# A change to a kernel

A Trainium2 kernel in raw Bass. Each change is traced through the code before it is run; then its result is given, and at the end why.

## The inputs

From the reference program:

~~~python
kernel_name = 'mk_prb_d1_jaxref_r8_0198f3'
~~~

The reference program's inputs, by name, type and shape:

~~~text
L0_attn_x: float32 [8, 512, 128]
L0_attn_Wq: float32 [128, 128]
L0_attn_bq: float32 [128]
L0_attn_Wk: float32 [128, 128]
L0_attn_bk: float32 [128]
L0_attn_Wv: float32 [128, 128]
L0_attn_bv: float32 [128]
L0_attn_Wo: float32 [128, 128]
L0_attn_bo: float32 [128]
L0_attn_attn_scale: float32 [1]
L0_ffn_Wr: float32 [128, 8]
L0_ffn_W1: float32 [8, 128, 512]
L0_ffn_b1: float32 [8, 512]
L0_ffn_W2: float32 [8, 512, 128]
L0_ffn_b2: float32 [8, 128]
L0_ffn_fw1: float32 [128, 512]
L0_ffn_fb1: float32 [512]
L0_ffn_fw2: float32 [512, 128]
L0_ffn_fb2: float32 [128]
~~~

## The kernel

This version passes the check below. Parts that the changes do not touch are left out, as marked.

~~~python
from contextlib import ExitStack
import concourse.bass as bass
from concourse import mybir
ALU = mybir.AluOpType
ACT = mybir.ActivationFunctionType
AX = mybir.AxisListType
F32 = mybir.dt.float32
BF16 = mybir.dt.bfloat16
I32 = mybir.dt.int32
P = 128
B, T = 8, 512
TOK = B * T
# ... lines 13 to 15 left out
G = 4
W = 32
CHUNK = 64
F = 512
FC = F // P
E, TOPK = 8, 2
CAP = max(int(1.25 * (1024 * TOPK / E)), 4)
SLOTS = E * CAP
ST = [(0, P), (P, P), (2 * P, CAP - 2 * P)]
# ... lines 25 to 30 left out
SROWS = QROWS + 2
# ... lines 32 to 43 left out
def moe_attention_kernel(nc, x, Wq, bq, Wk, bk, Wv, bv, Wo, bo, attn_scale,
# ... lines 45 to 54 left out
    with ctx:
        def sb(name, shape, dt=F32, c=ctx):
            return c.enter_context(nc.sbuf_tensor(name, shape, dt))
        def banks(name, n, c, dt=F32):
            return c.enter_context(nc.psum_tensor(name, [P, n, 512], dt))
# ... lines 60 to 65 left out
        ident = sb("ident", [P, P])
# ... lines 67 to 74 left out
        NBR = E * FC + FC + 2
# ... lines 76 to 87 left out
        fw2_s = sb("fw2_s", [P, FC, P], c=c1)
        hfb = sb("hfb", [P, FC, T], c=c1)
# ... lines 90 to 122 left out
        pt = banks("pt", 1, c1)
        pq = banks("pq", 2, c1)
        pl = banks("pl", 1, c1)
        ph = banks("ph", 2, c1)
        pw = banks("pw", 1, c1)
        py = banks("py", 1, c1)
# ... lines 129 to 171 left out
        s_xtc = sem("xgT_ready")
        s_h2 = sem("expert_h_in_psum")
        s_g2 = sem("expert_gelu_done")
# ... lines 175 to 188 left out
        B1C, FB1C, BQC, BKC = 0, E * FC, E * FC + FC, E * FC + FC + 1
        NG1 = 4
        with c1, nc.Block() as block:
            @block.sync
            def _(sp):
                sp.sem_inc(s_st[0], 1)
                sp.sem_inc(s_st[1], 1)
                for c in range(4):
# ... lines 197 to 199 left out
                    if c == 0:
                        for n, w in enumerate((Wq, Wk, Wv, Wo)):
                            sp.dma_start(wn[:, n, :], w).then_inc(s_wn, 16)
                        sp.dma_start(brows[0:E * FC, :], b1.rearrange("e (c p) -> (e c) p", p=P)).then_inc(s_rows, 16)
                        sp.dma_start(brows[FB1C:FB1C + FC, :], fb1.rearrange("(c p) -> c p", p=P)).then_inc(s_rows, 16)
# ... lines 205 to 216 left out
                for half in range(2):
                    sp.dma_start(xg_d.rearrange("(a p n) c -> a p (n c)", a=2, p=P)[half],
# ... lines 219 to 241 left out
            def _(pool):
                ch = Count(s_c0)
                pool.sem_inc(s_xnc, 1)
                ch.inc(pool.memset(ident[:, :], 0.0))
# ... lines 246 to 252 left out
                pool.affine_select(out=ident[:, :], in_=ident[:, :], compare_op=ALU.not_equal, fill=1.0,
# ... lines 254 to 256 left out
                for lo, base, step, channel, fill in ((CHUNK, -CHUNK, 0, 1, 0.0), (CHUNK, CHUNK, 1, -1, 0.0),
                                                      (0, 0, 1, -1, 0.0), (0, CHUNK - 1, 0, -1, HUGE)):
                    half = keep_min[:, lo:lo + CHUNK]
                    ch.inc(pool.affine_select(out=half, in_=half, compare_op=ALU.is_ge, fill=fill, base=base,
# ... lines 261 to 292 left out
            def _(dve):
# ... lines 294 to 347 left out
                def fallback_out(m):
                    dve.wait_ge(s_y, m + 1)
                    dve.tensor_tensor(yfb_all[:, m * TPB:(m + 1) * TPB, :] if isinstance(m, int)
                                      else yfb_all[:, bass.ds(m * TPB, TPB), :],
                                      py[:, 0, :].rearrange("p (j c) -> p j c", c=P),
# ... lines 353 to 403 left out
                for e in range(E):
# ... lines 405 to 411 left out
                    step(dve.scalar_tensor_tensor(out=ovf[:, :], in0=rank[:, :], scalar=float(CAP),
                                                  in1=elig[:, a, :], op0=ALU.is_gt, op1=ALU.mult))
                    step(dve.tensor_tensor(fb, fb, ovf[:, :], ALU.max))
                    step(dve.tensor_scalar(slotk[:, :, e], rank[:, :], float(e * CAP - 1), None, ALU.add))
# ... lines 416 to 426 left out
            def _(act):
                act.wait_ge(s_wt, 1)
                act.activation(wT[:, :, :], pq[:, 0, :].rearrange("p (w c) -> p w c", c=P), ACT.Copy).then_inc(s_wtc, 1)
                act.wait_ge(s_wt, 2)
                act.activation(bT[:, :], pl[:, 0, 0:NBR], ACT.Copy).then_inc(s_wtc, 1)
                for c, bank in enumerate((pq[:, 1, :], ph[:, 0, :], ph[:, 1, :])):
                    act.wait_ge(s_wt, 3 + c)
                    n = min(512, NBC - c * 512)
                    act.activation(bc[:, c * 512:c * 512 + n], bank[:, 0:n], ACT.Copy).then_inc(s_wtc, 1)
                act.sem_inc(s_g, 1)
                act.wait_ge(s_wtc, 5)
                act.sem_inc(s_wtc, 1)
                with act.Fori(0, B // 2) as i:
                    for k in range(2):
                        n = 2 * i + k
                        act.wait_ge(s_tr, n + 2)
                        act.wait_ge(s_st[k], 48 * i + 1)
                        act.activation(xnT[:, k, :], pt[:, 0, :], ACT.Copy).then_inc(s_xnT, 1)
                        for m in range(2):
                            act.wait_ge(s_qs, 2 * n + m + 2)
                            act.activation(parts[:, k, m, 0, :], qs[:, m, :], ACT.Copy).then_inc(s_p1, 1)
                        for m in range(2):
                            act.wait_ge(s_r1, 2 * n + m + 1)
                            act.activation(parts[:, k, m, 1, :], rem[:, m, :], ACT.Copy).then_inc(s_p2, 1)
                        for c in range(FC):
                            act.wait_ge(s_h, FC * n + c + 1)
                            act.activation(hfb[:, c, :], ph[:, c % 2, :], ACT.Gelu,
                                           bias=bT[:, FB1C + c:FB1C + c + 1]).then_inc(s_g, 1)
                act.wait_ge(s_z, 1)
                act.activation(pr[:, :, :], tmp[:, :, :], ACT.Exp).then_inc(s_e, 1)
            @block.tensor
            def _(pe):
                pe.sem_inc(s_tr, 1)
                pe.wait_ge(s_const, 6)
                pe.wait_ge(s_wn, 64)
                for w in range(4):
                    mm = pe.transpose(pq[:, 0, w * P:(w + 1) * P], wn[:, w, :], ident[:, :])
                mm.then_inc(s_wt, 1)
                pe.wait_ge(s_rows, 16 * 9)
                pe.transpose(pl[:, 0, 0:NBR], brows[:, :], ident[0:NBR, 0:NBR]).then_inc(s_wt, 1)
                for c, bank in enumerate((pq[:, 1, :], ph[:, 0, :], ph[:, 1, :])):
                    n = min(512, NBC - c * 512)
                    pe.matmul(bank[:, 0:n], ones_row[:, :], bcrow[:, c * 512:c * 512 + n],
                              start=True, stop=True).then_inc(s_wt, 1)
                pe.wait_ge(s_wl, 16)
                pe.wait_ge(s_wtc, NG1 + 2)
                pe.wait_ge(b_w, 32)
                def fb_first(n, k):
                    for c in range(FC):
                        pe.wait_ge(s_g, FC * n + max(c - 1, 0) + 1)
                        pe.matmul(ph[:, c % 2, :], fw1_s[:, c * P:(c + 1) * P], xnT[:, k % 2, :],
                                  start=True, stop=True).then_inc(s_h, 1)
                def fb_second(m, tiles):
                    if 0 in tiles:
                        pe.wait_ge(s_g, FC * m + FC + 1)
                        pe.wait_ge(s_yc, m + 1)
                    for t in tiles:
                        for c in range(FC):
                            mm = pe.matmul(py[:, 0, t * P:(t + 1) * P], hfb[:, c, t * P:(t + 1) * P],
                                           fw2_s[:, c, :], start=(c == 0), stop=(c == FC - 1))
                    if TPB - 1 in tiles:
                        mm.then_inc(s_y, 1)
                def batch(n, k, first=False):
                    pe.wait_ge(s_xn, n + 1)
                    for j in range(TPB):
                        mm = pe.transpose(pt[:, 0, j * P:(j + 1) * P], xn_s[:, k % 2, j, :], ident[:, :])
                    mm.then_inc(s_tr, 1)
                    if not first:
                        fb_second(n - 1, (0, 1))
                    pe.wait_ge(s_xnT, n + 1)
                    pe.wait_ge(s_qs, 2 * n + 1)
                    for m in range(2):
                        pe.matmul(pq[:, m, :], wT[:, m, :], xnT[:, k % 2, :], start=True, stop=True).then_inc(s_qk, 1)
                    pe.wait_ge(s_lc, n + 1)
                    for j in range(TPB):
                        mm = pe.matmul(pl[:, 0, j * E:(j + 1) * E], xnT[:, k % 2, j * P:(j + 1) * P], wr_s[:, :],
                                       start=True, stop=True)
                    mm.then_inc(s_lg, 1)
                    if not first:
                        fb_second(n - 1, (2, 3))
                    fb_first(n, k)
                batch(0, 0, first=True)
                with pe.Fori(0, B // 2 - 1) as i:
                    for k in (1, 2):
                        batch(2 * i + k, k)
                batch(B - 1, 1)
                fb_second(B - 1, range(TPB))
                for e in range(E):
                    a = e % 2
                    pe.wait_ge(s_el, e + 1)
                    pe.matmul(pw[:, 0, 0:NT], ones_bf[:, :], escan[:, a, :], start=True, stop=False)
# ... lines 518 to 523 stand in the diff
        w2_s = sb("w2_s", [P, 2, FC, P], c=cm)
        xg_s = sb("xg_s", [P, 2, 3, P], c=cm)
        xgT = sb("xgT", [P, 2, CAP], c=cm)
        y_s = sb("y_s", [P, 2, 3, P], c=cm)
        hide = sb("hide", [P, P], BF16, c=cm)
        ident_bf = sb("ident_bf", [P, P], BF16, c=cm)
        blkmax = sb("blkmax", [P, 2, H * 10], c=cm)
        cp = sb("cp", [P, 2, 8, P], BF16, c=cm)
        half = sb("half", [P, 2, HS, 8, P // 2], BF16, c=cm)
        quarter = sb("quarter", [P, HS, 8, P // 4], BF16, c=cm)
        eighth = sb("eighth", [P, HS, 8, P // 8], BF16, c=cm)
# ... lines 535 to 544 stand in the diff
        b_cp = sem("b_odd_slot_copied")
        b_h = sem("b_odd_slot_halved")
        b_q = sem("b_odd_maxima_steps")
        b_n = sem("b_negated_maxima")
        b_hi = sem("b_shift_high")
        b_sh = sem("b_shift_ready")
        b_t = sem("b_shift_in_psum")
        b_tc = sem("b_shiftT_ready")
        b_st = [sem(f"b_shift_stored{i}") for i in range(2)]
        def slot_pieces(s):
            out, at = [], 0
            for h in range(H):
                for qt in range(TPB):
                    done, n = 0, TPB - qt
                    while done < n:
                        g = at // 8
                        m = min(n - done, 4 - at % 4)
                        if g == s:
                            out.append((h, qt, qt + done, m, at % 8))
                        at += m
                        done += m
            return out
        with cm, nc.Block() as block:
            @block.sync
            def _(sp):
                def next_qk(p, k):
                    sp.wait_ge(b_s, p * NS + NS)
                    sp.sem_inc(s_pass, 1)
                    load_qk(sp, B - 1 - p, 1 - k, b_ld[1 - k])
                HB = B // 4
                with sp.Fori(1, HB) as i:
                    for k in range(2):
                        next_qk(2 * i + k, k)
                sp.wait_ge(s_sc, 16 * TOPK * NT)
                with sp.Fori(0, HB) as i:
                    for k in range(2):
                        next_qk(B // 2 + 2 * i + k, k)
                        for j in range(2):
                            e = 2 * (2 * i + k) + j
                            sp.wait_ge(s_y2, e + 1)
                            sp.sem_inc(s_pass, 1)
                            sp.dma_start(w1_s[:, j, :], W1.rearrange("e d f -> (e d) f")[bass.ds(e * P, P), :]).then_inc(s_we[j], 16)
                            sp.dma_start(w2_s[:, j, :, :],
                                         W2.rearrange("e f d -> (e f) d")[bass.ds(e * F, F), :].rearrange("(c p) n -> p c n", p=P)).then_inc(s_we[j], 16)
                            sp.dma_start(xg_s[:, j, 0:2, :],
                                         xg_d[bass.ds(e * CAP, 2 * P), :].rearrange("(s p) c -> p s c", p=P)).then_inc(s_we[j], 16)
                            sp.dma_start(xg_s[0:CAP - 2 * P, j, 2, :],
                                         xg_d[bass.ds(e * CAP + 2 * P, CAP - 2 * P), :]).then_inc(s_we[j], 16)
            @block.gpsimd
            def _(pool):
                ch = Count(s_c1)
                pool.sem_inc(s_yst, 2)
                ch.inc(pool.memset(hide[:, :], 0.0))
                ch.inc(pool.memset(ident_bf[:, :], 0.0))
                ch.wait(pool)
                pool.affine_select(out=ident_bf[:, :], in_=ident_bf[:, :], compare_op=ALU.not_equal, fill=1.0,
                                   base=0, pattern=[[-1, P]], channel_multiplier=1).then_inc(b_c, 1)
                for lo, base, step, channel, fill in ((0, 0, -1, 1, MASKED), (0, CHUNK - 1, 0, -1, MASKED),
                                                      (CHUNK, -CHUNK, -1, 1, MASKED), (CHUNK, -CHUNK, 0, 1, 0.0)):
                    half = hide[:, lo:lo + CHUNK]
                    ch.inc(pool.affine_select(out=half, in_=half, compare_op=ALU.is_ge, fill=fill, base=base,
                                              pattern=[[step, CHUNK]], channel_multiplier=channel))
                    ch.wait(pool)
                pool.sem_inc(b_c, 1)
                for t in range(NT):
                    for a in range(TOPK):
                        pool.indirect_dma_start(
                            out=xg_d[:, :], out_offset=bass.IndirectOffsetOnAxis(ap=idx[:, a, t:t + 1], axis=0),
                            in_=xn_all[:, t, :], in_offset=None,
                            bounds_check=SLOTS - 1, oob_is_err=False).then_inc(s_sc, 16)
                with pool.Fori(0, E // 2) as i:
                    for k in range(2):
                        e = 2 * i + k
                        pool.wait_ge(s_y2c, e + 2)
                        pool.dma_start(y_d[bass.ds(e * CAP, 2 * P), :].rearrange("(s p) c -> p s c", p=P),
                                       y_s[:, k, 0:2, :]).then_inc(s_ys[k], 16)
                        pool.dma_start(y_d[bass.ds(e * CAP + 2 * P, CAP - 2 * P), :],
                                       y_s[0:CAP - 2 * P, k, 2, :]).then_inc(s_ys[k], 16)
                        pool.wait_ge(s_ys[k], 32 * i + 32)
# ... lines 624 to 630 stand in the diff
                dve.sem_inc(s_y2c, 1)
                def odd_maxima(n, k, h, step):
                    dve.wait_ge(b_q, 3 * (2 * n + h) + step + 1)
                    if step == 0:
                        dve.wait_ge(b_h, 2 * HS * n + HS * (h + 1) + 2)
                        dve.tensor_tensor(quarter[:, :, :, :], half[:, h, :, :, 0:P // 4], half[:, h, :, :, P // 4:],
                                          ALU.max).then_inc(b_q, 1)
                    elif step == 1:
                        dve.tensor_tensor(eighth[:, :, :, :], quarter[:, :, :, 0:P // 8], quarter[:, :, :, P // 8:],
                                          ALU.max).then_inc(b_q, 1)
# ... lines 641 to 666 stand in the diff
                        ins = dve.tensor_reduce(negm[:, :, qt], v[:, :, at:at + TPB - qt], AX.X, ALU.max, negate=True)
                        at += TPB - qt
                        ins.then_inc(b_n, 1)
                    dve.wait_ge(b_n, TPB * n + TPB)
                    dve.wait_ge(b_t, n + 1)
                    dve.tensor_copy(shift[:, 0, :, :], negm[:, :, :]).then_inc(b_hi, 1)
                    dve.wait_ge(b_hi, n + 1)
                    dve.tensor_tensor(shift[:, 1, :, :], negm[:, :, :], shift[:, 0, :, :], ALU.subtract).then_inc(b_sh, 1)
                def expert_out(e, j):
                    dve.wait_ge(s_y2, e + 3)
                    dve.wait_ge(s_yst, e + 1)
                    dve.tensor_tensor(y_s[:, j, 0:2, :], py[:, 0, 0:2 * P].rearrange("p (s c) -> p s c", c=P),
                                      bc[:, bass.ds(e * P, P)].unsqueeze(1).to_broadcast([P, 2, P]), ALU.add)
                    dve.tensor_tensor(y_s[0:CAP - 2 * P, j, 2, :], py[0:CAP - 2 * P, 0, 2 * P:3 * P],
                                      bc[0:CAP - 2 * P, bass.ds(e * P, P)], ALU.add).then_inc(s_y2c, 1)
                with dve.Fori(0, B // 4) as i:
                    for k in range(2):
                        n = 2 * i + k
                        maxima(n, k, {})
                with dve.Fori(0, B // 4) as i:
                    for k in range(2):
                        n = 2 * i + k
                        maxima(B // 2 + n, k, {10: lambda: expert_out(2 * n, 0)})
                        expert_out(2 * n + 1, 1)
            @block.scalar
            def _(act):
                act.sem_inc(b_tc, 1)
                act.sem_inc(b_cp, 1)
                act.sem_inc(s_g2, 1)
                act.sem_inc(b_st[0], 1)
# ... lines 697 to 713 stand in the diff
                        n = 2 * i + k
                        for s in range(1, NS, 2):
                            copy_odd(n, s)
                        act.wait_ge(b_st[k], 16 * i + 1)
                        shift_rows(n, k, i)
                with act.Fori(0, B // 4) as i:
                    for k in range(2):
                        n = 2 * i + k
                        for s in range(NS):
                            j, o = s // (NS // 2), s % (NS // 2)
                            if s % 2:
# ... lines 725 to 731 stand in the diff
                        shift_rows(B // 2 + n, k, i)
                for k in range(2):
                    act.wait_ge(b_st[k], 16 * (B // 2) + 1)
            @block.tensor
            def _(pe):
                pe.sem_inc(b_s, 2 * NS)
                pe.sem_inc(b_t, 1)
                pe.sem_inc(s_y2, 2)
                pe.wait_ge(b_c, 2)
                def scores(n, k, s):
# ... lines 742 to 754 stand in the diff
                    mm.then_inc(b_s, 1)
                def batch_maxima(n, k, i, between):
                    pe.wait_ge(b_ld[1 - k], 16 * 18 * (i + 1))
                    for s in range(NS):
                        scores(n, k, s)
                        for piece in between.get(s, ()):
# ... lines 761 to 779 stand in the diff
                        pe.wait_ge(s_g2, FC * e + FC // 2 * (h + 1) + 1)
                        pe.wait_ge(s_y2c, e + 1)
                    s0, n = ST[s]
                    for c in range(FC // 2 * h, FC // 2 * (h + 1)):
                        mm = pe.matmul(py[0:n, 0, s * P:(s + 1) * P], hT[:, j, c, s0:s0 + n],
                                       w2_s[:, j, c, :], start=(c == 0), stop=(c == FC - 1))
                    if s == len(ST) - 1 and h == 1:
                        mm.then_inc(s_y2, 1)
                with pe.Fori(0, B // 4) as i:
                    for k in range(2):
                        n = 2 * i + k
                        batch_maxima(n, k, i, {})
                with pe.Fori(0, B // 4) as i:
                    for k in range(2):
                        n = 2 * i + k
                        between = {}
                        for j in range(2):
                            e, o = 2 * n + j, 10 * j
                            between.setdefault(o, []).append(lambda e=e, j=j: ex_turn(e, j, n))
                            for c in range(FC):
                                between.setdefault(o + 1 + c, []).append(lambda e=e, j=j, c=c: ex_first(e, j, c))
                            for s in range(len(ST)):
                                for h in range(2):
                                    at = min(o + 5 + 2 * s + h, o + 9)
                                    between.setdefault(at, []).append(lambda e=e, j=j, s=s, h=h: ex_second(e, j, s, h))
                        batch_maxima(B // 2 + n, k, i + B // 4, between)
        c12.close()
        c2 = ExitStack()
        pb = sb("pb", [P, RING, UNIT], c=c2)
        o_raw = sb("o_raw", [P, 2, T], c=c2)
        rd = sb("rd", [P, 2, TPB, G], c=c2)
        oq = sb("oq", [P, 2, TPB, H, D], c=c2)
        oT = sb("oT", [P, T], c=c2)
        idx_s = sb("idx_s", [P, 2, TOPK, TPB], I32, c=c2)
        acc = sb("acc", [P, 2, TPB, P], c=c2)
        acc2 = sb("acc2", [P, 2, TPB, P], c=c2)
        res = sb("res", [P, 2, TPB, P], c=c2)
        ps = banks("ps", 4, c2)
        po = banks("po", 2, c2)
        pv = banks("pv", 1, c2)
        px = banks("px", 1, c2)
        a_v = sem("v_in_psum")
        a_vc = sem("v_ready")
        a_s = sem("scores_in_psum")
        a_e = sem("probs_ready")
        a_m = sem("probs_masked")
        a_pv = sem("pv_done")
        a_oc = sem("o_raw_ready")
        a_t = sem("o_transposed")
        a_rd = sem("recip_ready")
        a_oq = sem("o_normalised")
        a_ot = sem("oT_in_psum")
        a_otc = sem("oT_ready")
        a_op = sem("attn_in_psum")
        a_g = [sem(f"gathered{i}") for i in range(2)]
        a_pc = sem("pool_chain")
        a_acc = sem("rest_summed")
        a_res = sem("result_ready")
        a_ost = sem("results_stored")
        a_out = [sem(f"out_stored{i}") for i in range(2)]
        NU = 5
        NGR = H // G
        UB = NU * NGR
        PRE = [(0, g) for g in range(NGR)]
        BODY = [(k, g) for k in (1, 2) for g in range(NGR)]
        LAST = [(1, g) for g in range(NGR)]
        def ring(at):
            k, g, u = at
            return (k * UB + g * NU + u) % RING
        def pieces(u):
            if u < 2:
                return [(2 * u + a, 3, a * 512, 512) for a in range(2)]
            if u < 4:
                return [x for a in range(2) for x in ((2 * (u - 2) + a, 2, a * 512, 384),
                                                       (2 * (u - 2) + a, 0, a * 512 + 384, 128))]
            return [(a, 1, a * 256, 256) for a in range(4)]
        with c2, nc.Block() as block:
            @block.sync
            def _(sp):
                def shifts(n, k):
                    sp.dma_start(qT[QROWS:SROWS, k, :, :],
                                 sh_d.rearrange("b (a r) t -> (b a) (r t)", a=2)[bass.ds(2 * n, 2), :].rearrange("a (h t) -> a h t", h=H)).then_inc(a_ld[k], 16)
                for k in range(2):
                    shifts(k, k)
                with sp.Fori(1, B // 2) as i:
                    for k in range(2):
                        n = 2 * i + k
                        sp.wait_ge(a_s, n * UB + UB)
                        sp.sem_inc(s_pass, 1)
                        sp.wait_ge(a_v, n + 1)
                        sp.sem_inc(s_pass, 1)
                        load_qk(sp, n, k, a_ld[k])
                        shifts(n, k)
                        sp.dma_start(xT2[:, k, :], xnT_d[:, bass.ds(n * T, T)]).then_inc(a_ld[k], 16)
            @block.gpsimd
            def _(pool):
                pool.sem_inc(a_ost, 2)
                STEPS = 8
                def rest(i, k):
                    n, slot = 2 * i + k, k % 2
                    tiles = bass.ds(n * TPB, TPB)
                    ch = Count(a_pc, n * STEPS)
                    def step(ins):
                        ch.inc(ins)
                        ch.wait(pool)
                    def wb(a):
                        return wgt[:, a, tiles].unsqueeze(2).to_broadcast([P, TPB, P])
                    step(pool.tensor_copy(idx_s[:, slot, :, :], idx[:, :, tiles]))
# ... lines 888 to 1010 left out
            def _(pe):
# ... lines 1012 to 1015 left out
                def project_v(i, k):
                    pe.wait_ge(a_res, 2 * i + k + 1)
                    for j in range(TPB):
                        mm = pe.matmul(pv[:, 0, j * P:(j + 1) * P], xT2[:, k % 2, j * P:(j + 1) * P], wT[:, 2, :],
                                       start=True, stop=True)
                    mm.then_inc(a_v, 1)
                def scores(i, k, g, u):
                    pe.wait_ge(a_e, (2 * i + k) * UB + g * NU + u + 1)
                    s = 2 * ((g * NU + u) % 2)
                    for a, kt, c0, nq in pieces(u):
                        h = g * G + a
                        o = ps[:, s + c0 // 512, c0 % 512:c0 % 512 + nq]
                        mm = pe.matmul(o, kT[0:SROWS, k % 2, h, kt * P:(kt + 1) * P], qT[0:SROWS, k % 2, h, 0:nq],
                                       start=(c0 % 512 == 0), stop=True, skip_group_check=True)
                    mm.then_inc(a_s, 1)
                def weighted(i, k, g, kt):
# ... lines 1032 to 1037 left out
                    for u in us:
                        for a, t, c0, nq in pieces(u):
                            if t == kt:
                                mm = pe.matmul(po[W * a:W * (a + 1), g % 2, 0:nq], v_s[:, k % 2, kt, g * G + a, :],
                                               pb[:, ring((k, g, u)), c0:c0 + nq], start=(kt == 3), stop=(kt == 1),
                                               skip_group_check=True)
                        if kt != 2:
                            mm.then_inc(a_pv, 1)
                def transposes(i, k, g):
# ... lines 1047 to 1049 left out
                    for j in range(TPB):
                        mm = pe.transpose(px[:, 0, j * P:(j + 1) * P], o_raw[:, g % 2, j * P:(j + 1) * P], ident[:, :])
                    mm.then_inc(a_t, 1)
                def transpose_out(i, k):
# ... lines 1054 to 1056 left out
                    for j in range(TPB):
                        mm = pe.transpose(pv[:, 0, j * P:(j + 1) * P],
                                          oq[:, k % 2, j, :, :].rearrange("p h d -> p (h d)"), ident[:, :])
                    mm.then_inc(a_ot, 1)
                def project_out(i, k):
                    pe.wait_ge(a_otc, 2 * i + k + 2)
                    for j in range(TPB):
                        mm = pe.matmul(pv[:, 0, j * P:(j + 1) * P], oT[:, j * P:(j + 1) * P], wT[:, 3, :],
                                       start=True, stop=True)
                    mm.then_inc(a_op, 1)
# ... lines 1067 to 1101 left out
def kernel(**inputs):
# ... lines 1103 to 1108 left out
    for name in _INS:
        a = _np.ascontiguousarray(inputs[name])
        arrays[f"in_{name}_dram"] = a
        args.append(nc.dram_tensor(f"in_{name}_dram", a.shape, _mybir.dt.from_np(a.dtype), kind="ExternalInput").ap())
    for i, (shape, dtype) in enumerate(_OUTS):
        dt = _mybir.dt.from_np(_np.dtype(dtype))
        args.append(nc.dram_tensor(f"out_{i}_dram", shape, dt, kind="ExternalOutput").ap())
# ... lines 1116 to 1118 left out
~~~

## The check

Each version is built for the chip and then run in the instruction-level simulator with its race detector on. The run must end, and the outputs must be finite and agree with the reference within bounds. A version can fail by a data race, a semaphore race, a deadlock, NaN or inf, wrong values, a read of memory that it has not written, or a refusal by the build. The simulator fills memory that was never written with NaN and refuses most reads of bytes that still belong to an earlier tile. The race detector takes semaphore waits and drains, with what follows from them, as order. Queue order serves between TensorE's matmuls and transposes, except in the row-tile case below; on another engine it does not order a compute instruction's write after an earlier compute instruction's read, whatever the distance. It also counts as data races, when nothing orders them, two engines on one PSUM bank and 32-partition quadrant, reads included; two matmuls from different row tiles of one tiling mode into one bank and quadrant; and two Pool instructions in which different Q7 cores both read or both write the same 16 partitions, the cores being counted from each operand's start partition. A wait on an engine's compute instruction covers its earlier compute instructions. Most reads of SBUF or PSUM bytes last written under another tensor's name are refused, padding included.

## Change 1, to the kernel above

~~~diff
--- before.py
+++ after.py
@@ -518,6 +518,8 @@
                     pe.matmul(pw[:, 0, 0:NT], after_bf[:, :], elig[:, a, :], start=False, stop=True).then_inc(s_rk, 1)
         NS = H * 10 // 8
         HS = NS // 4
+        def slot_bank(s):
+            return 4 if s % 2 else 2 * (s // 2 % 2)
         cm = ExitStack()
         hT = sb("hT", [P, 2, FC, CAP], c=cm)
         w1_s = sb("w1_s", [P, 2, F], c=cm)
@@ -535,10 +537,10 @@
         negm = sb("negm", [P, H, TPB], c=cm)
         shift = sb("shift", [P, 2, H, TPB], BF16, c=cm)
         shT = sb("shT", [P, 2, P], BF16, c=cm)
-        pm = banks("pm", 4, cm)
-        ph = banks("ph2", 2, cm)
+        pm = banks("pm", 6, cm)
+        ph = banks("ph2", 1, cm)
         py = banks("py2", 1, cm)
-        pt2 = banks("pt2", 1, cm)
+        py_shift = py[:, 0, 3 * P:3 * P + P // 2].bitcast(BF16)
         b_c = sem("b_consts")
         b_s = sem("b_scores_in_psum")
         b_m = sem("b_block_maxima")
@@ -624,7 +626,7 @@
                         pool.sem_inc(s_yst, 1)
             @block.vector
             def _(dve):
-                dve.sem_inc(b_m, 1)
+                dve.sem_inc(b_m, 2)
                 dve.sem_inc(b_q, 1)
                 dve.sem_inc(b_h, 2)
                 dve.sem_inc(b_sh, 1)
@@ -641,26 +643,28 @@
                     else:
                         odd = blkmax[:, k, :].rearrange("p (t o b) -> p t o b", o=2, b=8)[:, HS * h:HS * (h + 1), 1, :]
                         dve.tensor_reduce(odd, eighth[:, :, :, :], AX.X, ALU.max).then_inc(b_q, 1)
+                def halve(n, j):
+                    dve.wait_ge(b_cp, 2 * HS * n + j + 2)
+                    dve.tensor_tensor(half[:, j // HS, j % HS, :, :], cp[:, j % 2, :, 0:P // 2],
+                                      cp[:, j % 2, :, P // 2:], ALU.max).then_inc(b_h, 1)
                 def maxima(n, k, extra):
                     for s in range(NS):
                         if s % 2 == 0:
                             dve.wait_ge(b_s, 2 * NS + n * NS + s + 1)
                             dve.tensor_reduce(blkmax[:, k, s * 8:s * 8 + 8],
-                                              pm[:, 0:2, :].rearrange("p a (b c) -> p (a b) c", c=P),
+                                              pm[:, slot_bank(s):slot_bank(s) + 2, :].rearrange("p a (b c) -> p (a b) c", c=P),
                                               AX.X, ALU.max).then_inc(b_m, 1)
-                        else:
-                            j = s // 2
-                            dve.wait_ge(b_cp, 2 * HS * n + j + 2)
-                            dve.tensor_tensor(half[:, j // HS, j % HS, :, :], cp[:, j % 2, :, 0:P // 2],
-                                              cp[:, j % 2, :, P // 2:], ALU.max).then_inc(b_h, 1)
-                        if s in (11, 13, 15):
-                            odd_maxima(n, k, 0, (s - 11) // 2)
+                            if s >= 2:
+                                halve(n, s // 2 - 1)
+                        if s in (12, 14, 16):
+                            odd_maxima(n, k, 0, (s - 12) // 2)
                         if s in extra:
                             extra[s]()
+                    halve(n, NS // 2 - 1)
                     for step in range(3):
                         odd_maxima(n, k, 1, step)
                     dve.wait_ge(b_q, 6 * n + 7)
-                    dve.wait_ge(b_m, (n + 1) * (NS // 2) + 1)
+                    dve.wait_ge(b_m, (n + 1) * (NS // 2) + 2)
                     dve.wait_ge(b_sh, n + 1)
                     v, at = blkmax[:, k, :].rearrange("p (h b) -> p h b", h=H), 0
                     for qt in range(TPB):
@@ -697,17 +701,17 @@
                 act.sem_inc(b_st[1], 1)
                 def shift_rows(n, k, i):
                     act.wait_ge(b_t, n + 2)
-                    act.activation(shT[:, k, :], pt2[:, 0, 0:P // 2].bitcast(BF16), ACT.Copy).then_inc(b_tc, 1)
+                    act.activation(shT[:, k, :], py_shift, ACT.Copy).then_inc(b_tc, 1)
                     act.wait_ge(b_tc, n + 2)
                     act.dma_start(sh_d.rearrange("b r t -> (b r) t")[bass.ds((B - 1 - n) * P, P), :], shT[:, k, :]).then_inc(b_st[k], 16)
                 def copy_odd(n, s):
                     act.wait_ge(b_s, 2 * NS + n * NS + s + 1)
                     act.wait_ge(b_h, 2 * HS * n + s // 2 + 1)
                     act.activation(cp[:, (s // 2) % 2, :, :],
-                                   pm[:, 2:4, :].rearrange("p a (b c) -> p (a b) c", c=P), ACT.Copy).then_inc(b_cp, 1)
+                                   pm[:, 4:6, :].rearrange("p a (b c) -> p (a b) c", c=P), ACT.Copy).then_inc(b_cp, 1)
                 def gelu(e, j, c):
                     act.wait_ge(s_h2, FC * e + c + 1)
-                    act.activation(hT[:, j, c, :], ph[:, c % 2, 0:CAP], ACT.Gelu,
+                    act.activation(hT[:, j, c, :], ph[:, 0, 0:CAP], ACT.Gelu,
                                    bias=bT[:, bass.ds(B1C + e * FC + c, 1)]).then_inc(s_g2, 1)
                 with act.Fori(0, B // 4) as i:
                     for k in range(2):
@@ -725,7 +729,7 @@
                                 copy_odd(B // 2 + n, s)
                             if o == 0:
                                 act.wait_ge(s_xt, 2 * n + j + 1)
-                                act.activation(xgT[:, j, :], pt2[:, 0, 0:CAP], ACT.Copy).then_inc(s_xtc, 1)
+                                act.activation(xgT[:, j, :], ph[:, 0, 0:CAP], ACT.Copy).then_inc(s_xtc, 1)
                             if 1 <= o <= FC:
                                 gelu(2 * n + j, j, o - 1)
                         act.wait_ge(b_st[k], 16 * (B // 4) + 16 * i + 1)
@@ -742,13 +746,13 @@
                     pe.wait_ge(b_cp if s % 2 else b_m, n * (NS // 2) + s // 2 + 1)
                     fresh = set()
                     for h, qt, kt, m, at in slot_pieces(s):
-                        bank, c0 = 2 * (s % 2) + at // 4, (at % 4) * P
+                        bank, c0 = slot_bank(s) + at // 4, (at % 4) * P
                         pe.matmul(pm[:, bank, c0:c0 + m * P], qT[0:QROWS, 1 - k, h, qt * P:(qt + 1) * P],
                                   kT[0:QROWS, 1 - k, h, kt * P:(kt + m) * P],
                                   start=bank not in fresh, stop=False, skip_group_check=True)
                         fresh.add(bank)
                     for h, qt, kt, m, at in slot_pieces(s):
-                        bank, c0 = 2 * (s % 2) + at // 4, (at % 4) * P
+                        bank, c0 = slot_bank(s) + at // 4, (at % 4) * P
                         if kt == qt:
                             mm = pe.matmul(pm[:, bank, c0:c0 + P], ident_bf[:, :], hide[:, :],
                                            start=False, stop=True, skip_group_check=True)
@@ -761,19 +765,19 @@
                             piece()
                     pe.wait_ge(b_sh, n + 2)
                     pe.wait_ge(b_tc, n + 1)
-                    pe.transpose(pt2[:, 0, 0:P // 2].bitcast(BF16), shift[:, :, :, :].rearrange("p a h q -> p (a h q)"),
+                    pe.transpose(py_shift, shift[:, :, :, :].rearrange("p a h q -> p (a h q)"),
                                  ident_bf[:, :]).then_inc(b_t, 1)
                 def ex_turn(e, j, i):
                     pe.wait_ge(s_we[j], 64 * i + 64)
-                    pe.wait_ge(b_tc, B // 2 + i + 1)
+                    pe.wait_ge(s_g2, FC * e + 1)
                     for s, (s0, n) in enumerate(ST):
-                        mm = pe.transpose(pt2[:, 0, s0:s0 + n], xg_s[0:n, j, s, :], ident[0:n, 0:n])
+                        mm = pe.transpose(ph[:, 0, s0:s0 + n], xg_s[0:n, j, s, :], ident[0:n, 0:n])
                     mm.then_inc(s_xt, 1)
                 def ex_first(e, j, c):
                     if c == 0:
                         pe.wait_ge(s_xtc, e + 1)
-                    pe.wait_ge(s_g2, FC * e + max(c - 1, 0) + 1)
-                    pe.matmul(ph[:, c % 2, 0:CAP], w1_s[:, j, c * P:(c + 1) * P], xgT[:, j, :],
+                    pe.wait_ge(s_g2, FC * e + c + 1)
+                    pe.matmul(ph[:, 0, 0:CAP], w1_s[:, j, c * P:(c + 1) * P], xgT[:, j, :],
                               start=True, stop=True).then_inc(s_h2, 1)
                 def ex_second(e, j, s, h):
                     if s == 0:
~~~

### Trace

1. Hunks in diff order.
 - `slot_bank(s)`: odd slots get bank 4, even slots get 0 or 2 in turn.
 - PSUM: `pm` goes from 4 to 6 banks and `ph` from 2 to 1. `pt2` goes, and `py_shift` is `py[:, 0, 384:448]` as bf16.
 - Vector start: `b_m` is seeded with 2 instead of 1.
 - `maxima`: the halving moves into `halve`, one even slot later. `odd_maxima(…, 0, …)` moves to slots 12, 14, 16, and the `b_m` end wait is +2.
 - Scalar: `shift_rows` reads `py_shift`, `copy_odd` reads `pm[:, 4:6]`, and `gelu` and the `xgT` copy read `ph[:, 0]`.
 - Tensor `scores`: banks come from `slot_bank`.
 - Tensor transposes: the shift goes to `py_shift`. `ex_turn` writes `ph` and waits on `s_g2`. `ex_first` uses one bank and waits `FC * e + c + 1`.

2. Sizes. `shift` is [P, 2, H, TPB] and is transposed to 128 partitions, so 2*H*4 = 128 and H = 16. Then NS = 20, HS = 5, FC = 4, CAP = 320. PSUM is 6 + 1 + 1 = 8 banks, which fits. `py_shift` is 64 fp32 words, or 128 bf16 columns, starting at word 384. Expert outputs use words 0:384 of the same bank, so the bytes are disjoint but the bank is shared.

3. Even slots. With running index q = 10n + s/2, the tensor queue waits `b_m` ≥ q + 1. With seed 2, reduces 0..q-2 are done. Slot s=0 uses banks 0-1, s=2 uses 2-3, s=4 uses 0-1, s=18 uses 2-3, and the next batch's s=0 uses 0-1. Index q shares banks with q-2, so the wait is exact. The end wait, 10(n+1)+2, covers all ten reduces.

4. Odd slots. Index q waits `b_cp` ≥ q + 1 with seed 1, so copy q-1 is done before banks 4-5 are rewritten. `copy_odd` now reads `pm[:, 4:6, :]`, matching `slot_bank` = 4 plus `at // 4`. Scalar is on banks 4-5 and Vector on 0-3, so they never share a `pm` bank.

5. Do the moved halvings stall? `halve(n, j)` runs at s = 2j+2, and j=9 after the loop. `copy_odd` for j waits `b_h` ≥ 10n+j+1 with seed 2, so it needs halve j-2. Copy 2 needs halve 0, run at s=2, and slot 2 depends only on older work. At s=12 step 0 needs `b_h` 10n+7, that is halves 0..4; halve 5 has just been issued. For h=1 the need is 10n+12, all ten, and halve 9 precedes it. Overwriting `half` in the next batch is behind the `b_q` 6n+7 wait. No cycle here.

6. Single `ph`. `ex_turn` for e waits `s_g2` ≥ 4e+1. Scalar seeds 1, so all gelus of e-1 have read `ph`. `ex_first` c=0 waits `s_xtc` ≥ e+1, the copy of this expert's transpose. For c=1 the wait 4e+2 means gelu 0 is done, and c=3 needs gelu 2. Scalar runs gelu c in slot o+1+c, one slot before the next matmul is asked for. Order and progress both hold.

7. The shift region against expert accumulation on the tensor queue. For j=1 the second-layer pieces sit after slots 15, 16, 17, 18, 19, 19. The shift transpose follows slot 19, so no group is open across it. The Trainium skill's PSUM page says a 2-byte transpose clears the bank's written bits, but the next group begins with `start=(c == 0)`, so that costs nothing.

8. Who else touches the `py` bank while the shift transpose writes it? The passing code held the shift in `pt2`, a bank Vector never read. Now Vector's `expert_out` reads `py[:, 0, 0:2 * P]` and `py[0:CAP - 2 * P, 0, 2 * P:3 * P]`. Take the first trip of the second loop, batch 4, i=0, k=0.
 - Vector: `maxima(4, …)` ends with the subtraction `.then_inc(b_sh, 1)`, bringing `b_sh` to 6. Then comes `expert_out(1, 1)`, which waits `s_y2` ≥ 4 and `s_yst` ≥ 2.
 - Tensor: after slot 19, `pe.wait_ge(b_sh, n + 2)` needs 6 and `pe.wait_ge(b_tc, n + 1)` needs 5. Then `pe.transpose(py_shift, …)`.

9. Is there an edge between those two? The `b_sh` increment precedes `expert_out(1, 1)` on Vector, so the transpose's wait does not cover that read. The `b_tc` value 5 is the seed plus the shift copies of batches 0..3, and says nothing of that Vector read. In the other direction, `s_y2` = 4 is the seed 2 plus experts 0 and 1, the second raised by `ex_second` in slot 19, before the transpose; it does not cover the transpose. `s_yst` ≥ 2 is met by its printed `pool.sem_inc(s_yst, 2)`. The `s_y2c` wait that orders `expert_out(1)` against tensor writes stands in the `ex_second` of the next expert, after this transpose.

10. So the transpose (write, all four quadrants of the `py` bank) and the two Vector adds (reads of the same bank) are unordered. They are also close in time: both become ready when the `b_sh` subtraction completes. The Trainium skill's PSUM page says a tensor write and a Vector read of one bank and quadrant collide even on disjoint columns, and that guarding must be by bank and quadrant. The check counts that as a data race. It recurs for batches 5, 6 and 7.

11. A second pair: `shift_rows` on Scalar reads `py_shift` after `b_t` ≥ 6, and `expert_out(1, 1)` reads `py` with no wait on `b_tc` or `b_t`. Reads against reads in one bank also count. By contrast, Scalar's read against the next `ex_second` closes: that waits on `s_g2` raised by later gelus on the Scalar queue, and a wait covers earlier instructions there.

12. The first loop, batches 0..3, has no expert work, so `py` is touched only by the transpose and Scalar, ordered by `b_t` and `b_tc`. `expert_out(2 * n, 0)` at s=10 comes before that batch's `b_sh` increment, so it is ordered before the transpose.

13. Weighing: bank rotation, halving and single `ph` close. No deadlock or build refusal shows in the printed lines. The shared `py` bank leaves an unordered write/read pair in batch 4 on every schedule, so a data race reported as a PSUM bank conflict is the forecast.

Verdict before the run: it fails with a data race (chance of passing: 4 in 100).

### Result

The version failed with a data race.

~~~text
PsumBankConflict: PSUM bank conflict (core 0): PE WRITE(py2) and the earlier DVE READ(py2) both use PSUM bank 7, partitions 0-31, and nothing orders them: the earlier instruction is DVE instruction #412 and engine PE is only synchronized with DVE instructions through #411.
Prior Instruction I-2241 : DVE TensorTensor out=[dt.float32@y_s_set+384:[[768, 128], [1, 256]]] in=[dt.float32@py2_set:[[512, 128], [1, 256]], dt.float32@bc_set:R[DVE_tmp_2246][[1409, 128], [0, 2], [1, 128]]] op=AluOpType.add 
Current Instruction I-3717 :  PE Matmult wait:S[b_shiftT_ready]>=R[PE_tmp_3714] out=[dt.bfloat16@py2_set+768:[[1024, 128], [1, 128]]] in=[dt.bfloat16@ident_bf_set:[[128, 128], [1, 128]], dt.bfloat16@shift_set:[[128, 128], [1, 128]]] start_tensor_calc=True stop_tensor_calc=True is_transpose=True tile_size=(128, 128) tile_position=(0, 0)  update:S[b_shift_in_psum]++1
~~~

## Trying a fix

Steps 8 to 10 found it: I-3717 is the `py_shift` transpose, DVE #412 (I-2241) the first add of `expert_out`, and `b_sh` covers Vector only through #411. Moving the region to `ph`, which Vector never reads, also removes step 11's pair; `ex_turn` then needs its `b_tc` wait back.

~~~diff
--- before.py
+++ after.py
@@ -541,5 +541,5 @@
         ph = banks("ph2", 1, cm)
         py = banks("py2", 1, cm)
-        py_shift = py[:, 0, 3 * P:3 * P + P // 2].bitcast(BF16)
+        py_shift = ph[:, 0, 3 * P:3 * P + P // 2].bitcast(BF16)
         b_c = sem("b_consts")
         b_s = sem("b_scores_in_psum")
@@ -770,4 +770,5 @@
                 def ex_turn(e, j, i):
                     pe.wait_ge(s_we[j], 64 * i + 64)
+                    pe.wait_ge(b_tc, B // 2 + i + 1)
                     pe.wait_ge(s_g2, FC * e + 1)
                     for s, (s0, n) in enumerate(ST):
~~~

Only the tensor queue and Scalar touch `ph`. Before each shift transpose, `ex_second` has waited for `s_g2` of all four gelus, and `b_tc` covers the previous shift copy. The restored wait, 5 for n = 0, counts the seed and copies 0 to 3, all queued before the next `xgT` copy, so no cycle appears. Words 384 to 447 lie beyond `CAP` = 320, and PSUM stays at eight banks. A left-out line remains the main risk. Chance of passing: 92 in 100.

The patched version passed the check.

The run confirms the move of `py_shift` to `ph` together with the restored `b_tc` wait, though not on a chip. It cures the fault and keeps the eight-bank layout; it gives up placing the shift beside the expert outputs. For j=1 the restored wait is already met. The forecast's "Before each shift transpose, `ex_second` has waited" is false for batches 0 to 3, which have no expert work; there `ph` holds only shifts.

## Why change 1 failed

The deciding rule is the check's: two engines on one PSUM bank and 32-partition quadrant need an order, even where their columns are disjoint. An increment covers nothing that its engine issues later. Before the change, `pt2` kept these lines safe, since Vector does not read it in the printed code.

Results on a chip would be at risk if the two overlap: the Trainium skill's PSUM page reports `PSUM_COLLISION` and wrong read data for a TensorE write with a VectorE read, disjoint columns included.

The trace in hindsight. Steps 8 to 10 decided it, and they hold. Step 11's second pair, Scalar's read of `py_shift` against the same Vector read, was not reported; the run stopped earlier. The patched version does not have it, because the region now lies in a bank that Vector does not read. The closings of the bank rotation, the delayed halvings and the single `ph` bank agree with the pass of the patched version, which keeps them.

Step 6's closing of `ph` held without the shift there; with it, the next `ex_turn` also needs the `b_tc` wait.

To carry over. When a tile is moved into spare columns of another tile's PSUM bank, list every engine's access to that bank and check that any two by different engines in one 32-partition quadrant are ordered, in one direction or the other; a semaphore raised just before another access to the bank does not cover it.
